# A change to a kernel

A Trainium2 kernel in raw Bass. Each change is traced through the code before it is run; then its result is given, and at the end why.

## The inputs

From the reference program:

~~~python
kernel_name = 'mk_flamingo_gated_d4_seqx_r8_b2e90d'
~~~

The reference program's inputs, by name, type and shape:

~~~text
x: float32 [8, 128, 128]
ctx_1024: float32 [8, 77, 128]
g_xattn: float32 [4]
g_ffn: float32 [4]
L0_xattn_W: float32 [128, 128]
L0_xattn_b: float32 [128]
L0_ffn_clip_x: float32 [1]
L0_ffn_clip_down: float32 [1]
L0_ffn_w_gate: float32 [352, 128]
L0_ffn_w_up: float32 [352, 128]
L0_ffn_w_down: float32 [128, 352]
L1_xattn_Wq: float32 [128, 128]
L1_xattn_bq: float32 [128]
L1_xattn_Wk: float32 [128, 128]
L1_xattn_bk: float32 [128]
L1_xattn_Wv: float32 [128, 128]
L1_xattn_bv: float32 [128]
L1_xattn_Wo: float32 [128, 128]
L1_xattn_bo: float32 [128]
L1_ffn_w_gate: float32 [512, 128]
L1_ffn_w_up: float32 [512, 128]
L1_ffn_w_down: float32 [128, 512]
L2_xattn_w_sim: float32 [384]
L2_xattn_b_sim: float32 [1]
L2_xattn_W_qv: float32 [512, 128]
L2_xattn_b_qv: float32 [128]
L2_ffn_w_gate: float32 [352, 128]
L2_ffn_w_up: float32 [352, 128]
L2_ffn_w_down: float32 [128, 352]
L3_xattn_w_q: float32 [128, 128]
L3_xattn_w_k: float32 [128, 128]
L3_xattn_w_v: float32 [128, 128]
L3_xattn_w_o: float32 [128, 128]
L3_ffn_W_in: float32 [128, 512]
L3_ffn_b_in: float32 [512]
L3_ffn_W_out: float32 [512, 128]
L3_ffn_b_out: float32 [128]
~~~

## The kernel

This version passes the check below. Parts that the changes do not touch are left out, as marked.

~~~python
from contextlib import ExitStack
import concourse.bass as bass
from concourse import mybir
F32 = mybir.dt.float32
BF16 = mybir.dt.bfloat16
ALU = mybir.AluOpType
ACT = mybir.ActivationFunctionType
AX = mybir.AxisListType
P = 128
B = 8
HB = B // 2
HT = HB * P
# ... lines 13 to 15 left out
I1 = 512
ROUND = 12582912.0
ROUND_HALVES = 6291456.0
EPS = 1e-5
QUAD = 32
GROUPS = ((0, 2), (2, 6), (6, 10))
# ... lines 22 to 27 stand in the diff
        self.e = P // heads
        self.per_quad = QUAD // self.e
        self.ub = unit_batches
        self.units = B // unit_batches
        self.cols = self.per_quad * S
        self.width = heads * S
# ... lines 34 to 41 left out
    def piece_of_scores(self, sb4, i):
        if self.ub == 2:
            half = sb4[:, :, i * self.cols:(i + 1) * self.cols]
        else:
            half = sb4[:, 2 * i:2 * i + 2, 0:self.cols]
        return half.rearrange("p j (h s) -> p j h s", s=S)
H1 = Heads(8, 2)
H3 = Heads(16, 1)
UPDATES = [2, 2, H1.units, B, 2, 2, H3.units, 3]
# ... lines 51 to 53 left out
def z_count(l, g):
    return HB * (2 * sum(k not in PLAIN for k in range(l)) + g + 1)
# ... lines 56 to 59 left out
N_PLACE1, N_PLACE3 = placements(H1), placements(H3)
def flamingo_stack(nc, x, ctx_in, g_xattn, g_ffn,
# ... lines 62 to 65 left out
    with ExitStack() as ctx:
        def sb(name, shape, dt=F32):
            return ctx.enter_context(nc.sbuf_tensor(name, shape, dt))
        def bank(name, shape=(P, 512), dt=F32):
            return ctx.enter_context(nc.psum_tensor(name, list(shape), dt))
        X = sb("X", [P, B, P])
        Z = sb("Z", [P, B, P])
        ZT = sb("ZT", [P, B, P])
        ZQ = sb("ZQ", [P, B, P])
        ZCT = sb("ZCT", [P, B, P], BF16)
        TMP = sb("TMP", [P, B, P])
        stats = sb("stats", [P, B, 6])
        meanvar = sb("meanvar", [P, B, 2])
        veps = sb("veps", [P, B])
        rstd = sb("rstd", [P, B])
        minus_half = sb("minus_half", [P, B])
# ... lines 82 to 84 left out
        ident = sb("ident", [P, P])
# ... lines 86 to 96 left out
        sig = sb("sig", [P, 2])
# ... lines 98 to 100 left out
        HC = sb("HC", [P, 4096], BF16)
        ZC = HC[:, 0:B * P].rearrange("p (b d) -> p b d", b=B)
# ... lines 103 to 119 left out
        WF0c = HC[:, 1024:1792].rearrange("p (c d) -> p c d", c=6)
# ... lines 121 to 125 left out
        WD0c = HC[:, 1792:2176]
        WD0T = sb("WD0T", [P, 3, P], BF16)
        wd0s = sb("wd0s", [P, 1])
        wd0i = sb("wd0i", [P, 1])
        wd0a = sb("wd0a", [P, 1])
        wf0a = sb("wf0a", [P, 6])
        diag = sb("diag", [P, P])
# ... lines 133 to 139 stand in the diff
        gs0 = sb("gs0", [P, 6])
        hm = sb("hm", [P, 8])
        hm1 = sb("hm1", [P, B])
        WQ1 = sb("WQ1", [P, P])
        WK1 = sb("WK1", [P, P])
# ... lines 145 to 153 left out
        hmask1 = sb("hmask1", [P, H1.per_quad])
        hmask3 = sb("hmask3", [P, H3.per_quad])
        KT1 = A2[:, 0 * B * S:1 * B * S].rearrange("p (b s) -> p b s", b=B)
        KB1 = sb("KB1", [P, B, H1.per_quad, S])
        KT3 = A2[:, 1 * B * S:2 * B * S].rearrange("p (b s) -> p b s", b=B)
        KB3 = sb("KB3", [P, B, H3.per_quad, S])
        V1 = sb("V1", [S, B, H1.n, H1.e + 1])
        V3 = sb("V3", [S, B, H3.n, H3.e + 1])
        VC1 = sb("VC1", [P, B, H1.ch, 3 * (H1.e + 1)])
        VC3 = sb("VC3", [P, B, H3.ch, 3 * (H3.e + 1)])
        QT = TMP
# ... lines 165 to 167 left out
        rcu = sb("rcu", [P, 2 * H1.n])
# ... lines 169 to 200 left out
        be = sb("be", [B, 2, P])
# ... lines 202 to 218 left out
        F4T = HC[:, :].bitcast(F32)[:, 0:2 * W4]
        WF2Q = WF2[:, :, :].rearrange("p k s -> p (k s)")
        H2T = A2[:, :].rearrange("p (b c d) -> p b c d", b=B, c=3)
        H2P = [WF1[:, :, :].rearrange("p (b c) d -> p b (c d)", b=HB),
               SG[:, 0:HB * 384].rearrange("p (b d) -> p b d", b=HB)]
# ... lines 224 to 229 stand in the diff
        bin3 = sb("bin3", [P, 4])
        WOUT = sb("WOUT", [P, 4, P])
        WOUTd = sb("WOUTd", [P, 4, P])
        wouta = sb("wouta", [P, 4])
        wouts = sb("wouts", [P, 4])
# ... lines 235 to 238 left out
        SBK = [SB4[:, i, :] for i in range(4)]
        TB = [bank(f"TB{i}") for i in range(2)]
        OB = [bank(f"OB{i}") for i in range(2)]
# ... lines 242 to 244 left out
        def signal(name):
            return ctx.enter_context(nc.semaphore(name))
# ... lines 247 to 295 left out
        s_g_pm = signal("g_pm")
        s_g_rows = signal("g_rows")
        s_gates_act = signal("gates_act")
        s_gelu = signal("gelu")
        s_gu = signal("gu")
# ... lines 301 to 328 left out
        s_ln_aggr = signal("ln_aggr")
# ... lines 330 to 338 left out
        s_rstd = signal("rstd")
# ... lines 340 to 374 left out
        s_wint = signal("wint")
# ... lines 376 to 384 left out
        s_x_ready = signal("x_ready")
        s_x_biased = signal("x_biased")
        s_xb = signal("xb")
        s_z_q = signal("z_q")
        s_z_ready = signal("z_ready")
# ... lines 390 to 396 stand in the diff
        s_zt_codes = signal("zt_codes")
        block = ctx.enter_context(nc.Block())
        @block.sync
        def _(eng):
            def load(dst, src, name):
                eng.dma_start(dst, src).then_inc(name, 16)
            def load_x(g):
                load(X[:, g * HB:(g + 1) * HB, :],
# ... lines 405 to 424 left out
            for k, w in enumerate((a3_wq, a3_wk, a3_wv, a3_wo)):
# ... lines 426 to 468 left out
            for n, (b0, b1) in enumerate(LAST):
                eng.wait_ge(s_x_ready, XR[7] + n + 1)
                eng.dma_start(out[b0:b1, :, :].rearrange("b t d -> t b d"),
                              TMP[:, b0:b1, :]).then_inc(s_out_stored, 16)
            eng.wait_ge(s_out_stored, 16 * len(LAST))
        @block.gpsimd
        def _(eng):
            v = nc.gpsimd
            steps = [0]
            def step(ins):
                steps[0] += 1
                ins.then_inc(s_pool_step, 1)
            def settle():
                eng.wait_ge(s_pool_step, steps[0])
# ... lines 483 to 493 left out
            v.tensor_copy(identb[:, :], ident[:, :]).then_inc(s_consts, 1)
            v.tensor_scalar(centre[:, :], ident[:, :], -1.0 / P, None, ALU.add).then_inc(s_centre, 1)
            v.memset(PN[:, :, S:S + 1], 1.0).then_inc(s_pn_ones, 1)
            def rsqrt(l, g):
                b = slice(g * HB, (g + 1) * HB)
                eng.wait_ge(s_ln_aggr, HB * (2 * l + g + 1))
                step(v.tensor_scalar(veps[:, b], meanvar[:, b, 1], EPS, None, ALU.add))
                settle()
                v.tensor_tensor(rstd[:, b], veps[:, b], minus_half[:, b], ALU.pow).then_inc(s_rstd, 1)
            def rsqrt_and_guard(l, g, least, name):
                b = slice(g * HB, (g + 1) * HB)
                eng.wait_ge(s_ln_aggr, HB * (2 * l + g + 1))
                step(v.tensor_scalar(vtiny[:, b], meanvar[:, b, 1], EPS, least * least, ALU.add, ALU.mult))
                settle()
                v.tensor_tensor(dtiny[:, b], vtiny[:, b], plus_half[:, b], ALU.pow).then_inc(name, 1)
                step(v.tensor_scalar(veps[:, b], meanvar[:, b, 1], EPS, None, ALU.add))
                settle()
                v.tensor_tensor(rstd[:, b], veps[:, b], minus_half[:, b], ALU.pow).then_inc(s_rstd, 1)
# ... lines 512 to 518 left out
            v.memset(SP[:, :, :].rearrange("p u (b k) -> p (u b) k", b=2)[:, :, H1.width:H1.pad], 0.0).then_inc(s_pads, 1)
            v.memset(V1[:, :, :, H1.e:H1.e + 1], 1.0).then_inc(s_v_ones, 1)
            v.memset(V3[:, :, :, H3.e:H3.e + 1], 1.0).then_inc(s_v_ones, 1)
# ... lines 522 to 531 left out
            def add_bias(row, gate, normalised):
                step(v.tensor_tensor(row[:, :], row[:, :], tg[:, gate:gate + 1].to_broadcast([P, P]), ALU.mult))
                settle()
                eng.wait_ge(s_z_ready, normalised)
                v.tensor_tensor(X[:, :, :], X[:, :, :], row[:, :].unsqueeze(1).to_broadcast([P, B, P]),
                                ALU.add).then_inc(s_x_biased, 1)
# ... lines 538 to 557 left out
            step(v.tensor_tensor(WIN[:, :, :], WINT[:, :, :], wini[:, :].unsqueeze(2).to_broadcast([P, 4, P]), ALU.mult))
# ... lines 559 to 561 left out
            for op in (ALU.add, ALU.subtract):
# ... lines 563 to 571 left out
            block_keys(H3, KT3, KB3, hmask3, s_kb3, 4)
            rsqrt(4, 0)
            rsqrt(4, 1)
            eng.wait_ge(s_ld_qv, 32)
            add_bias(bqv, 2, z_count(4, 1))
# ... lines 577 to 587 left out
                v.tensor_tensor(dst, r, m, ALU.mult).then_inc(s_f4_done, 1)
            rsqrt_and_guard(5, 1, 1e-12, s_f4_tiny)
            fp4_times_scale(1, ZQ[:, HB:B, :].rearrange("p b (k s) -> p (b k) s", s=16), HB * P // 16)
            for q in range(3):
                if q == 2:
                    eng.wait_ge(s_h_ready, 22)
# ... lines 594 to 604 stand in the diff
        @block.scalar
        def _(eng):
            act = nc.scalar.activation
            def evac(dst, src, name):
                act(dst, src, ACT.Copy).then_inc(name, 1)
            eng.wait_ge(s_consts, 1)
            flat = VC1[:, :, :, :].rearrange("p b c k -> p (b c k)")
            evac(flat, zero[:, 0:1].to_broadcast(list(flat.shape)), s_v_zero)
            def half(t, g):
                return t[:, g * HB:(g + 1) * HB, :]
            def cols(bank_, n=P, count=HB):
                return bank_[:, 0:count * n].rearrange("p (b d) -> p b d", d=n)
            def z_transposed(l, g):
                eng.wait_ge(s_zt_psum, ZTN[l] + g + 1)
                evac(half(ZT, g), cols(TB[g]), s_zt)
            def context(g):
                eng.wait_ge(s_ct_psum, g + 1)
                evac(half(CT, g), TB[g][:, 0:HB * S].rearrange("p (b s) -> p b s", s=S), s_ct)
            def tokens(g):
                eng.wait_ge(s_zt_psum, g + 1)
                evac(half(ZT, g), cols(OB[g]), s_zt)
# ... lines 626 to 630 left out
            def exponentials(g):
                eng.wait_ge(s_s_sub, g + 1)
                eng.wait_ge(s_rstd, g + 1)
                for b in range(g * HB, (g + 1) * HB):
                    act(PR[:, b, :], PR[:, b, :], ACT.Exp, scale=rstd[:, b:b + 1]).then_inc(s_a0_exp, 1)
            def first_values(g):
                eng.wait_ge(s_u0_psum, g + 1)
                evac(U0[0:S, g * HB:(g + 1) * HB, :], OB[g][0:S, :].rearrange("p (b d) -> p b d", d=P), s_u0)
# ... lines 639 to 641 left out
            def rectified(g):
                eng.wait_ge(s_a0_o, g + 1)
                act(half(TMP, g), cols(OB[g]), ACT.Relu).then_inc(s_a0_relu, 1)
# ... lines 645 to 657 left out
            act(clip_e[:, :], clips[:, :], ACT.Exp, scale=-1.0).then_inc(s_gates_act, 1)
# ... lines 659 to 682 left out
            def z_transposed_for_codes(k, banks=TB):
                for g in range(2):
                    eng.wait_ge(s_zc_psum, k + g + 1)
                    evac(half(ZT, g), cols(banks[g]), s_zt_codes)
# ... lines 687 to 694 left out
            for k in range(2):
                act(WF1r[:, 512 * k:512 * (k + 1)], WF1[:, 4 * k:4 * k + 4, :].rearrange("p c d -> p (c d)"),
                    ACT.Copy, scale=wscale[:, k:k + 1], bias=ROUND).then_inc(s_wf1_sum, 1)
# ... lines 698 to 702 left out
            act(bq1s[:, :], bq1[:, :], ACT.Copy, scale=float(H1.e) ** -0.5).then_inc(s_act_step, 1)
            for n in range(6):
# ... lines 705 to 708 left out
                eng.wait_ge(s_gu, n + 1)
                act(SG[0:r, n * HT:(n + 1) * HT], SBK[2 * (n % 2)][0:r, :],
                    ACT.Silu, scale=gs0[0:r, c:c + 1]).then_inc(s_silu, 1)
# ... lines 712 to 718 left out
                if n == 3:
                    act(WF1r[:, 1024:1536], WF1[:, 8:12, :].rearrange("p c d -> p (c d)"),
                        ACT.Copy, scale=wscale[:, 2:3], bias=ROUND).then_inc(s_wf1_sum, 1)
# ... lines 722 to 725 left out
            act(WF1c[:, :, :].rearrange("p c d -> p (c d)"), WF1r[:, 0:1536], ACT.Copy,
                bias=-ROUND).then_inc(s_wf1_code, 1)
            for n in range(6):
# ... lines 729 to 733 left out
                act(HC[0:r, n * HT:(n + 1) * HT], HQ[0:r, n * HT:(n + 1) * HT],
                    ACT.Copy, bias=-ROUND).then_inc(s_h_code, 1)
# ... lines 736 to 746 left out
            def less_mean(l, g, batches=None):
                for b in batches or range(g * HB, (g + 1) * HB):
                    eng.wait_ge(s_ln_aggr, 2 * HB * l + b + 1)
                    act(Z[:, b, :], X[:, b, :], ACT.Identity, scale=-1.0,
                        bias=meanvar[:, b, 0:1]).then_inc(s_z_ready, 1)
            def attention(l, hd, qscale, qbias, obias, units_before, early=None, between=None, behind=None):
# ... lines 753 to 755 left out
                def queries(g):
                    eng.wait_ge(s_qt_psum, 2 * (l // 4) + g + 1)
                    src = cols((TB[0] if l == 2 else SBK[1], OB[1])[g])
                    if qbias is not None:
                        eng.wait_ge(s_act_step, 1)
                        act(half(QT, g), src, ACT.Identity, bias=qbias, scale=qscale).then_inc(s_qt, 1)
                    else:
                        act(half(QT, g), src, ACT.Copy, scale=qscale).then_inc(s_qt, 1)
# ... lines 764 to 769 left out
                for k in range(hd.units + 2):
                    n = units_before + k
                    if k < hd.units:
                        if l == 6:
                            eng.wait_ge(s_rstd, 2 * l + k // HB + 1)
                        for i in range(2):
                            eng.wait_ge(s_a_sub, 2 * n + i + 1)
                            part = SP[:, k % 2, hd.piece_at(i):hd.piece_at(i) + PIECE]
                            if l == 6:
                                act(part, part, ACT.Exp, scale=rstd[:, k:k + 1]).then_inc(s_a_exp, 1)
# ... lines 780 to 805 left out
                    if l == 2 and k == 0:
                        eng.wait_ge(s_wf2_n, 1)
                        act(W2A, W2N, ACT.Abs, scale=4194304.0).then_inc(s_wf2_abs, 1)
# ... lines 809 to 813 left out
            def z_codes_transposed(g):
                eng.wait_ge(s_zc_psum, 2 + g + 1)
                evac(half(ZCT, g), TBb[g][:, 0:HT].rearrange("p (b d) -> p b d", d=P), s_zct)
            def silu1(b):
                eng.wait_ge(s_f1_gs, b // HB + 1)
                eng.wait_ge(s_gu, 6 + b + 1)
                act(SG[:, b * 512:(b + 1) * 512], SBK[2 * (b % 2)][:, :], ACT.Silu,
                    scale=gs1[:, b:b + 1]).then_inc(s_silu, 1)
            def scale1(n):
                eng.wait_ge(s_f1_cs, n + 1)
                for b in ((0, 1), (2, 3), (4, 5), (6,), (7,))[n]:
                    act(HQ[:, b * 512:(b + 1) * 512], H[:, b * 512:(b + 1) * 512], ACT.Copy,
                        scale=cs1[:, b:b + 1], bias=ROUND).then_inc(s_f1_q, 1)
            def codes1(b):
                eng.wait_ge(s_h1t_psum, b + 1)
                act(HC[:, b * 512:(b + 1) * 512], TB[b % 2][:, :], ACT.Copy,
                    bias=-ROUND).then_inc(s_h1_code_late, 1)
# ... lines 831 to 863 left out
            for g in range(2):
                eng.wait_ge(s_pt_psum, 2 + g + 1)
                evac(half(PT, g)[0:S], SBK[2 + g][0:S, :].rearrange("p (b d) -> p b d", d=P), s_pt)
            eng.wait_ge(s_kb3, B)
            for g in range(2):
                eng.wait_ge(s_hq_psum, g + 1)
                evac(half(HQT, g), cols(OB[g]), s_hqt)
            def f4_abs(n, nb):
                at = slice(n % 2 * W4, n % 2 * W4 + nb * 16)
                eng.wait_ge(s_f4_n, n + 1)
                act(F4A[:, at], F4N[:, at], ACT.Abs, scale=4194304.0).then_inc(s_f4_abs, 1)
            def silu2(batches):
                for b in batches:
                    eng.wait_ge(s_gu, 14 + b + 1)
                    act(SG[:, b * I0:(b + 1) * I0], SBK[2 * (b % 2)][:, 0:I0], ACT.Silu).then_inc(s_silu, 1)
            def h2_transposed(batches):
                for b in batches:
                    eng.wait_ge(s_h2t_psum, b + 1)
                    evac(H2T[:, b, :, :], cols(TB[b % 2], count=3), s_h2t)
            less_mean(5, 0)
            eng.wait_ge(s_wf2_psum, 1)
            evac(WF2T[:, 0:4, :], cols(SBK[2]), s_wf2t)
            eng.wait_ge(s_wf2_psum, 2)
            evac(WF2T[:, 4:6, :], cols(SBK[3], count=2), s_wf2t)
            f4_abs(0, HB * P // 16)
            less_mean(5, 1)
            eng.wait_ge(s_wf2_psum, 3)
            eng.wait_ge(s_pads, 1)
            evac(WD2T[:, 0:2, :], cols(OB[0], count=2), s_wf2t)
            evac(WD2T[0:96, 2, :], OB[0][0:96, 2 * P:3 * P], s_wf2t)
# ... lines 894 to 900 stand in the diff
            silu2(range(2, 4))
            f4_abs(2, NB4)
            silu2(range(4, 6))
            f4_abs(3, NB4)
            silu2(range(6, 8))
            f4_abs(4, NB4)
            h2_transposed(range(0, 4))
            f4_abs(5, NB4)
            nc.scalar.preload_act_table(ACT.Exp)
            h2_transposed(range(4, 6))
# ... lines 911 to 917 stand in the diff
                eng.wait_ge(s_gu, 22 + n + 1)
                act(H[:, n * HT:(n + 1) * HT], SBK[n % 4][:, :], ACT.Gelu,
                    scale=gs3[:, c:c + 1], bias=bin3[:, c:c + 1]).then_inc(s_gelu, 1)
            eng.wait_ge(s_f3_qi, 1)
            for n in range(4, 8):
                act(SG[:, n * HT:(n + 1) * HT], H[:, n * HT:(n + 1) * HT],
                    ACT.Copy, scale=qi[:, 3:4], bias=ROUND).then_inc(s_f3_q, 1)
        @block.vector
        def _(eng):
            v = nc.vector
            ts, tt, stt = v.tensor_scalar, v.tensor_tensor, v.scalar_tensor_tensor
            steps = [0]
            def step(ins):
                steps[0] += 1
                ins.then_inc(s_dve_step, 1)
                return steps[0]
            def settle():
                eng.wait_ge(s_dve_step, steps[0])
            def half(t, g):
                return t[:, g * HB:(g + 1) * HB, :]
            def hb(g):
                return slice(g * HB, (g + 1) * HB)
            def cols(bank_, n=P, count=HB):
                return bank_[:, 0:count * n].rearrange("p (b d) -> p b d", d=n)
            def absmax(dst, src, axis=AX.X):
                return v.tensor_reduce(dst, src, axis, ALU.max, apply_absolute_value=True)
            def mean_and_variance(g):
                settle()
                for b in range(g * HB, (g + 1) * HB):
                    v.bn_aggr(meanvar[:, b, :], stats[:, b, :]).then_inc(s_ln_aggr, 1)
# ... lines 948 to 955 left out
            def normalise(l, g):
                eng.wait_ge(s_rstd, 2 * l + g + 1)
                for b in range(g * HB, (g + 1) * HB):
                    ts(Z[:, b, :], X[:, b, :], meanvar[:, b, 0:1], rstd[:, b:b + 1],
                       ALU.subtract, ALU.mult).then_inc(s_z_ready, 1)
# ... lines 961 to 966 left out
            def global_max(k, src, axis):
                absmax(pm[:, 0:1], src, axis).then_inc(s_g_pm, 1)
# ... lines 969 to 981 left out
           mask[:, :], ident[:, :].rearrange("p (q h e) -> p h q e", q=4, e=hd.e), AX.XY, ALU.add).then_inc(s_hmasks, 1)
            def softmax_in(g, n):
# ... lines 984 to 986 left out
                tt(half(PR, g), cols(SBK[g], S),
                   mx[:, hb(g)].unsqueeze(2).to_broadcast([P, HB, S]), ALU.subtract).then_inc(s_s_sub, 1)
# ... lines 989 to 994 left out
            def softmax_inverse(g, done):
                eng.wait_ge(s_dve_step, done)
                return step(v.reciprocal(rc[:, hb(g)], sm[:, hb(g)]))
            def softmax_times(g, done):
                eng.wait_ge(s_dve_step, done)
# ... lines 1000 to 1003 left out
            def rounded_wd0():
# ... lines 1005 to 1007 left out
                ts(diag[:, :], ident[:, :], wd0s[:, 0:1], None, ALU.mult).then_inc(s_wf0_code, 1)
# ... lines 1009 to 1012 left out
                ts(WD0c[:, 0:I0], WD0q[:, :], ROUND, ROUND, ALU.add, ALU.subtract).then_inc(s_wf0_code, 1)
            def added0(g):
                eng.wait_ge(s_gates_act, 2)
                eng.wait_ge(s_a0_relu, g + 1)
                stt(half(X, g), half(TMP, g), tg[:, 0:1], half(X, g), ALU.mult, ALU.add).then_inc(s_x_ready, 1)
# ... lines 1018 to 1038 left out
            eng.wait_ge(s_z_ready, z_count(1, 0))
            step(absmax(pm[:, 1:2], half(Z, 0), AX.XY))
            eng.wait_ge(s_dve_step, scaled_f0)
            ts(WF0c[:, :, :], WF0q[:, :, :], ROUND, ROUND, ALU.add, ALU.subtract).then_inc(s_wf0_code, 1)
            normalise(1, 1)
            eng.wait_ge(s_z_ready, z_count(1, 1))
            step(absmax(gm2[:, 0:1], half(Z, 1), AX.XY))
            settle()
            tt(pm[:, 0:1], gm2[:, 0:1], pm[:, 1:2], ALU.max).then_inc(s_g_pm, 1)
# ... lines 1048 to 1057 left out
            for g in range(2):
                eng.wait_ge(s_zt_codes, g + 1)
# ... lines 1060 to 1063 left out
                ts(half(ZCT, g), half(ZQ, g), ROUND, None, ALU.subtract).then_inc(s_zct0, 1)
# ... lines 1065 to 1078 left out
            absmax(pm[:, 0:1], hm[:, 0:6], AX.X).then_inc(s_g_pm, 1)
            eng.wait_ge(s_wf1_sum, 6)
            ts(WF1r[:, 0:1536], WF1r[:, 0:1536], ROUND + 1.0, ROUND - 1.0, ALU.min, ALU.max).then_inc(s_wf1_round, 1)
# ... lines 1082 to 1091 left out
            def rounded(n, scaled_done):
                r = I0C[n % 3]
                eng.wait_ge(s_dve_step, scaled_done)
                ts(HQ[0:r, n * HT:(n + 1) * HT], SG[0:r, n * HT:(n + 1) * HT], -128.0, ROUND,
                   ALU.max, ALU.add).then_inc(s_f0_q, 1)
            done = scaled(0)
            for n in range(6):
# ... lines 1099 to 1102 left out
                done = after
            eng.wait_ge(s_wf0t, 4)
            for g in range(2):
# ... lines 1106 to 1109 left out
                tt(half(X, g), half(TMP, g), half(X, g), ALU.add).then_inc(s_x_ready, 1)
# ... lines 1111 to 1113 left out
            def attention(l, hd, units_before, first_half, behind, between):
                gate = l // 2
                def update(u):
# ... lines 1117 to 1121 left out
                    stt(X[:, b, :], OB[1][:, 256:256 + hd.ub * P].rearrange("p (b d) -> p b d", d=P),
                        tg[:, gate:gate + 1], X[:, b, :], ALU.mult, ALU.add).then_inc(s_x_ready, 1)
# ... lines 1124 to 1134 left out
                def maxima_and_differences(u):
# ... lines 1136 to 1141 left out
                    def top(i):
                        step(v.tensor_reduce(most(i), hd.piece_of_scores(SB4, i), AX.X, ALU.max))
                        return steps[0]
                    def less(i, top_done):
                        eng.wait_ge(s_dve_step, top_done)
                        at = hd.piece_at(i)
                        tt(SP[:, u % 2, at:at + PIECE].rearrange("p (j h s) -> p j h s", j=rows, s=S),
                           hd.piece_of_scores(SB4, i),
                           most(i).unsqueeze(3).to_broadcast([P, rows, hd.per_quad, S]),
                           ALU.subtract).then_inc(s_a_sub, 1)
# ... lines 1152 to 1155 left out
                def stats_of_unit(u):
                    eng.wait_ge(s_x_ready, XR[l] + u + 1)
                    for b in range(u * hd.ub, (u + 1) * hd.ub):
                        step(v.bn_stats(stats[:, b, :], X[:, b, :]))
                for k in range(-1, hd.units + 2):
                    if k + 1 < hd.units:
# ... lines 1162 to 1164 left out
                    if k + 1 < hd.units:
                        between(k + 1)
                    if k == hd.units:
                        first_half()
                    if 2 <= k <= hd.units:
                        divide(k - 1)
                    if k >= 2:
                        update(k - 2)
# ... lines 1173 to 1181 stand in the diff
            def weights_between(u):
                if u == 0:
                    settle()
                    step(ts(w2s, w2a, 1.0 / 6.0, 1e-12, ALU.mult, ALU.max))
                    settle()
# ... lines 1187 to 1190 left out
                if u == 1:
                    eng.wait_ge(s_winr, 1)
                    step(absmax(wina[:, :], WINT[:, :, :]))
                    eng.wait_ge(s_ld_f3, 112)
                    step(absmax(wouta[:, :], WOUT[:, :, :]))
# ... lines 1196 to 1204 left out
            def largest_z(g):
                eng.wait_ge(s_z_ready, z_count(3, g))
                return step(absmax(am1[:, hb(g)], half(Z, g)))
            def z_scale(g, done):
                eng.wait_ge(s_f1_tiny, g + 1)
                eng.wait_ge(s_dve_step, done)
                return step(stt(qd1[:, hb(g)], am1[:, hb(g)], 1.0 / 127.0, dtiny[:, hb(g)], ALU.mult, ALU.max))
            def z_inverse(g, done):
                eng.wait_ge(s_dve_step, done)
                return step(v.reciprocal(qi1[:, hb(g)], qd1[:, hb(g)]))
            def z_times(g, done):
                eng.wait_ge(s_dve_step, done)
                return step(tt(half(ZQ, g), half(Z, g), qi1[:, hb(g)].unsqueeze(2).to_broadcast([P, HB, P]), ALU.mult))
            def z_codes(g, done):
                eng.wait_ge(s_dve_step, done)
                ts(half(ZC, g), half(ZQ, g), ROUND, ROUND, ALU.add, ALU.subtract).then_inc(s_z_q, 1)
            def gate_factor1(g):
                eng.wait_ge(s_rstd, 6 + g + 1)
                b = hb(g)
                stt(gs1[:, b], qd1[:, b], wneg[:, 0:1], rstd[:, b], ALU.mult, ALU.mult).then_inc(s_f1_gs, 1)
            def limits1(g):
                eng.wait_ge(s_rstd, 6 + g + 1)
# ... lines 1227 to 1248 left out
            def guarded1(n, done):
                eng.wait_ge(s_dve_step, done)
                return step(stt(hr1[:, pieces(n)], hm1[:, pieces(n)], 1.0 / 127.0, lim1[:, pieces(n)],
                                ALU.mult, ALU.max))
            def code_scale1(n, done):
                eng.wait_ge(s_dve_step, done)
                v.reciprocal(cs1[:, pieces(n)], hr1[:, pieces(n)]).then_inc(s_f1_cs, 1)
            def codes1(b):
                eng.wait_ge(s_h1t_psum, b + 1)
                ts(HC[:, b * 512:(b + 1) * 512], TB[b % 2][:, :], ROUND, None, ALU.subtract).then_inc(s_h1_code, 1)
# ... lines 1259 to 1261 left out
            def update1(b):
                at = b % HB if b < HB + 2 else b - (HB + 2)
                bank_ = OB[1] if HB <= b < HB + 2 else OB[0]
                stt(X[:, b, :], bank_[:, at * P:(at + 1) * P], co1[:, b:b + 1], X[:, b, :],
                    ALU.mult, ALU.add).then_inc(s_x_ready, 1)
# ... lines 1267 to 1300 left out
            ts(R2T[:, :, :], CT[:, :, :], w3col[:, 2:3], w3col[:, 0:1], ALU.mult, ALU.add).then_inc(s_r2t, 1)
# ... lines 1302 to 1331 left out
            ts(be[:, 0, :], TB[0][0:B, 0:P], bm[:, 0:1], None, ALU.subtract).then_inc(s_bt_sub, 1)
# ... lines 1333 to 1342 left out
            def z_times_hq(g):
                eng.wait_ge(s_hqt, g + 1)
                tt(half(ZHT, g), half(HQT, g), half(ZT, g), ALU.mult).then_inc(s_zht, 1)
            def added_weights(g):
                for b in range(g * HB, (g + 1) * HB):
                    stt(WAD[:, b, :], WQV[:, 3, :], hcT[:, b:b + 1], WQV[:, 0, :],
                        ALU.mult, ALU.add).then_inc(s_wad, 1)
# ... lines 1350 to 1362 left out
            def fp4_top(n):
                at, src = fp4_blocks(n)
                if n < 2:
                    eng.wait_ge(s_z_ready, z_count(5, n))
# ... lines 1367 to 1369 left out
            def fp4_scale(n, done):
                at, _ = fp4_blocks(n)
                eng.wait_ge(s_dve_step, done)
# ... lines 1373 to 1378 left out
            def fp4_spread(n, done):
                eng.wait_ge(s_f4_tiny, n + 1)
                eng.wait_ge(s_dve_step, done)
                return step(stt(by_token(f4m, n), by_token(f4a, n), 1.0 / 6.0, per_token(dtiny, n),
                                ALU.mult, ALU.max))
            def fp4_z_scale(n):
                eng.wait_ge(s_rstd, 10 + n + 1)
                return step(tt(by_token(f4s, n), by_token(f4m, n), per_token(rstd, n), ALU.mult))
            def fp4_inverse(n, done):
                at, _ = fp4_blocks(n)
                eng.wait_ge(s_dve_step, done)
                return step(v.reciprocal(f4i[:, at], (f4m if n < 2 else f4s)[:, at]))
            def fp4_numbers(n, done):
                at, src = fp4_blocks(n)
                nb = at.stop - at.start
                eng.wait_ge(s_dve_step, done)
                tt(F4N[:, at.start * 16:at.stop * 16].rearrange("p (k s) -> p k s", s=16), src,
                   f4i[:, at].unsqueeze(2).to_broadcast([P, nb, 16]), ALU.mult).then_inc(s_f4_n, 1)
            def fp4_round(n, nb):
# ... lines 1398 to 1401 left out
                stt(F4N[:, at], F4A[:, at], ROUND_HALVES, F4T[:, at], ALU.max, ALU.subtract).then_inc(s_f4_r, 1)
# ... lines 1403 to 1406 left out
            def added4(g):
                eng.wait_ge(s_a2_y, g + 1)
                stt(half(X, g), cols(SBK[g]), tg[:, 2:3], half(X, g), ALU.mult, ALU.add).then_inc(s_x_ready, 1)
            def token_stats(l, b):
                return step(v.bn_stats(stats[:, b, :], X[:, b, :]))
            def added5(g):
                eng.wait_ge(s_f2_o, g + 1)
                stt(half(X, g), cols(OB[g]), tg[:, 6:7], half(X, g), ALU.mult, ALU.add).then_inc(s_x_ready, 1)
# ... lines 1415 to 1443 left out
            scale = fp4_scale(2, top)
            inverse = fp4_inverse(2, scale)
# ... lines 1446 to 1448 left out
            for q in range(1, 4):
                top = fp4_top(2 + q)
                scale = fp4_scale(2 + q, top)
                inverse = fp4_inverse(2 + q, scale)
# ... lines 1453 to 1461 left out
            for i in range(2):
                at = W4 + i * I0
                tt(H2P[1][:, 2 + i, 0:I0].rearrange("p (k s) -> p k s", s=16),
# ... lines 1465 to 1467 left out
            def second_inputs(u):
                if u == 0:
                    added5(1)
                if u == 1:
                    stats_of(6, 1, XR[6])
            def first_half_f3():
# ... lines 1474 to 1497 stand in the diff
            settle()
            global_max(3, hm[:, :], AX.X)
            step(ts(qs[:, 3:4], gm[:, 3:4], 1e-8, 1.0 / 32767.0, ALU.max, ALU.mult))
            settle()
            v.reciprocal(qi[:, 3:4], qs[:, 3:4]).then_inc(s_f3_qi, 1)
            eng.wait_ge(s_f3_qi, 1)
            def code3(n):
                ts(HQ[:, n * HT:(n + 1) * HT], SG[:, n * HT:(n + 1) * HT], ROUND, None,
                   ALU.subtract).then_inc(s_f3_code, 1)
            def scaled3(n):
                return step(ts(SG[:, n * HT:(n + 1) * HT], H[:, n * HT:(n + 1) * HT], qi[:, 3:4], ROUND,
                               ALU.mult, ALU.add))
            done = scaled3(0)
            for n in range(4):
                after = scaled3(n + 1) if n < 3 else None
                eng.wait_ge(s_dve_step, done)
                code3(n)
                done = after
# ... lines 1516 to 1521 left out
            for n, (b0, b1) in enumerate(LAST):
                eng.wait_ge(s_f3_o, n + 1)
                stt(TMP[:, b0:b1, :], cols((OB[0], OB[1], TB[0])[n], count=b1 - b0), hscale[:, 1:2], XB[:, b0:b1, :], ALU.mult, ALU.add).then_inc(s_x_ready, 1)
        @block.tensor
        def _(eng):
            mm = nc.tensor.matmul
            tr = nc.tensor.transpose
            def half(t, g):
                return t[:, g * HB:(g + 1) * HB, :]
            def halves(g):
                return [(i, g * HB + i) for i in range(HB)]
            def keep_busy(n, bank_):
                for _ in range(n):
                    mm(bank_[:, :], identb[:, :], identb[:, :].unsqueeze(1).to_broadcast([P, 4, P]),
                       start=True, stop=True)
            eng.wait_ge(s_consts, 1)
            keep_busy(4, OB[1])
            def transpose_z(l, g, n, src=None, name=s_z_ready, sig=s_zt_psum, banks=TB):
                eng.wait_ge(name, n)
                for i, b in halves(g):
                    last = tr(banks[g][:, i * P:(i + 1) * P], (src or Z)[:, b, :], ident[:, :])
                last.then_inc(sig, 1)
# ... lines 1544 to 1580 left out
            mm(SBK[0][:, P:2 * P], W0[:, :], centre[:, :], start=True, stop=True).then_inc(s_w0t_psum, 1)
# ... lines 1582 to 1619 left out
            def global_max(k):
                eng.wait_ge(s_g_pm, k + 1)
# ... lines 1622 to 1627 left out
            mm(SBK[2][:, 0:3], ones[:, :], wsum[:, :], start=True, stop=True).then_inc(s_wf1_mean, 1)
# ... lines 1629 to 1642 left out
            for g in range(2):
                eng.wait_ge(s_zt_codes, g + 1)
                values_of(WV1[:, :], OB[g], g)
            def transpose_wd0():
# ... lines 1647 to 1651 left out
                mm(TB[1][:, 256:256 + P], ones[:, :], diag[:, :], start=True, stop=True).then_inc(s_wf0_psum, 1)
# ... lines 1653 to 1655 left out
            for n in range(6):
# ... lines 1657 to 1668 left out
                mm(SBK[2 * (n % 2) + 1][0:r, :], WF0T[:, 3 + c, 0:r], rhs, start=True, stop=True).then_inc(s_gu, 1)
# ... lines 1670 to 1700 left out
            def attention(l, hd, wq, wo, kb, kname, vc, vname, vcount, units_before, x_before, behind=None):
# ... lines 1702 to 1721 left out
                if l == 2:
                    eng.wait_ge(s_x_ready, XR[2])
                    mm(OB[0][:, 0:P], ones[0:1, :], bout[:, :], start=True, stop=True).then_inc(s_tbo_psum, 1)
# ... lines 1725 to 1815 left out
            def transpose_z_codes(g):
                eng.wait_ge(s_z_q, g + 1)
                eng.wait_ge(s_a_te, 3 * H1.units)
                for i, b in halves(g):
                    last = tr(TBb[g][:, i * P:(i + 1) * P], ZC[:, b, :], identb[:, :])
                last.then_inc(s_zc_psum, 1)
# ... lines 1822 to 1824 left out
            def gate_up1(batches):
                for b in batches:
                    if b == 0:
                        eng.wait_ge(s_a_sub, 2 * H1.units)
# ... lines 1829 to 1834 left out
                    mm(SBK[2 * (b % 2) + 1][:, :], ZCT[:, b, :], WF1T[:, 4:8, :].rearrange("p c d -> p (c d)"),
                       start=True, stop=True).then_inc(s_gu, 1)
# ... lines 1837 to 1852 left out
            def down1(b):
                if b == 0:
                    eng.wait_ge(s_a_on, H1.units)
# ... lines 1856 to 1914 left out
            tr(TB[0][0:B, 0:P], mxc[:, :], ident[:, :]).then_inc(s_bt_row, 1)
# ... lines 1916 to 1919 left out
            tr(TB[1][:, 0:B], bt[:, :], ident[0:B, 0:B]).then_inc(s_bt_col, 1)
# ... lines 1921 to 1962 left out
            for b in range(B):
# ... lines 1964 to 1980 left out
                mm(SBK[2 * (b % 2) + 1][:, 2 * P:I0], ZT[:, b, :], WF2T[:, 5, 0:96], start=True, stop=True).then_inc(s_gu, 1)
# ... lines 1982 to 1989 left out
            eng.wait_ge(s_wint, 1)
            def last_of_f2(b):
# ... lines 1992 to 2005 left out
                for c in range(3):
                    last = tr(TB[b % 2][:, c * P:(c + 1) * P], H2P[b // HB][:, b % HB, c * P:(c + 1) * P], ident[:, :])
# ... lines 2008 to 2015 left out
                down2(B - 1)
            eng.wait_ge(s_w3q, 1)
            attention(6, H3, W3T[:, 0, :], W3T[:, 3, :], KB3, s_kb3, VC3, s_vc3_placed, 16 * N_PLACE3,
                      H1.units, XR[6], end_of_f2)
            eng.wait_ge(s_a_sub, 2 * (H1.units + H3.units))
# ... lines 2021 to 2039 stand in the diff
            keep_busy(7, SBK[0])
            eng.wait_ge(s_x_ready, XR[7])
            for c in range(4):
                eng.wait_ge(s_f3_code, c + 1)
                if c == 0:
                    eng.wait_ge(s_f3_qi, 1)
                for i in range(HB):
                    last = mm(OB[0][:, i * P:(i + 1) * P], HQ[:, c * HT + i * P:c * HT + (i + 1) * P],
# ... lines 2048 to 2050 left out
            for i in range(HB):
                for c in range(4):
                    at = (4 + c) * HT + i * P
                    last = mm((OB[1], TB[0])[i // 2][:, i % 2 * P:(i % 2 + 1) * P], HQ[:, at:at + P], WOUTd[:, c, :],
# ... lines 2055 to 2077 left out
~~~

## The check

Each version is built for the chip and then run in the instruction-level simulator with its race detector on. The run must end, and the outputs must be finite and agree with the reference within bounds. A version can fail by a data race, a semaphore race, a deadlock, NaN or inf, wrong values, a read of memory that it has not written, or a refusal by the build. The simulator fills memory that was never written with NaN and refuses most reads of bytes that still belong to an earlier tile. The race detector takes semaphore waits and drains, with what follows from them, as order. Queue order serves between TensorE's matmuls and transposes, except in the row-tile case below; on another engine it does not order a compute instruction's write after an earlier compute instruction's read, whatever the distance. It also counts as data races, when nothing orders them, two engines on one PSUM bank and 32-partition quadrant, reads included; two matmuls from different row tiles of one tiling mode into one bank and quadrant; and two Pool instructions in which different Q7 cores both read or both write the same 16 partitions, the cores being counted from each operand's start partition. A wait on an engine's compute instruction covers its earlier compute instructions. Most reads of SBUF or PSUM bytes last written under another tensor's name are refused, padding included.

## Change 1, to the kernel above

~~~diff
--- before.py
+++ after.py
@@ -22,6 +22,7 @@
 NCH = 10
 LAST = ((0, HB), (HB, HB + 2), (HB + 2, B))
 PIECE = 8 * S
+PARTS7 = ((HB, HB + 2), (HB + 2, HB + 3), (HB + 3, B))
 class Heads:
     def __init__(self, heads, unit_batches):
         self.n = heads
@@ -133,7 +134,7 @@
         wd0row = sb("wd0row", [P, P])
         pm = sb("pm", [P, 2])
         gm = sb("gm", [P, 4])
-        gm2 = sb("gm2", [P, 1])
+        gm2 = sb("gm2", [P, 3])
         qs = sb("qs", [P, 4])
         qi = sb("qi", [P, 4])
         hscale = sb("hscale", [P, 2])
@@ -224,6 +225,13 @@
         WIN = sb("WIN", [P, 4, P])
         gs3 = sb("gs3", [P, 4])
         WINT = sb("WINT", [P, 4, P])
+        WINTC = WINT[:, :, :].rearrange("p c d -> p (c d)").bitcast(BF16)[:, 0:4 * P].rearrange("p (c d) -> p c d", c=4)
+        Z16 = HC[:, 2 * B * P:3 * B * P].bitcast(mybir.dt.int16)
+        ZLOW = Z16.bitcast(mybir.dt.uint8).rearrange("p (n two) -> p n two", two=2)[:, :, 0]
+        ZHIGH = Z16.bitcast(mybir.dt.int8).rearrange("p (n two) -> p n two", two=2)[:, :, 1]
+        ZLC = HC[:, 0:B * P]
+        ZHC = HC[:, B * P:2 * B * P]
+        away = sb("away", [P, 1])
         wina = sb("wina", [P, 4])
         wins = sb("wins", [P, 4])
         wini = sb("wini", [P, 4])
@@ -390,7 +398,10 @@
         s_zc_psum = signal("zc_psum")
         s_zct = signal("zct")
         s_zct0 = signal("zct0")
-        s_zct3 = signal("zct3")
+        s_z16 = signal("z16")
+        s_z_low = signal("z_low")
+        s_z_high = signal("z_high")
+        s_z_away = signal("z_away")
         s_zht = signal("zht")
         s_zt = signal("zt")
         s_zt_psum = signal("zt_psum")
@@ -594,11 +605,16 @@
                     v.memset(H2P[1][:, :, I0:384], 0.0).then_inc(s_pads, 1)
                 b = 2 * q % HB
                 fp4_times_scale(2 + q, H2P[q // 2][:, b:b + 2, 0:I0].rearrange("p b (k s) -> p b k s", s=16), NB4)
-            for l in range(6, 8):
-                rsqrt(l, 0)
-                rsqrt(l, 1)
+            rsqrt(6, 0)
+            rsqrt(6, 1)
+            rsqrt(7, 0)
+            for b0, b1 in PARTS7:
+                eng.wait_ge(s_ln_aggr, HB * 14 + b1)
+                step(v.tensor_scalar(veps[:, b0:b1], meanvar[:, b0:b1, 1], EPS, None, ALU.add))
+                settle()
+                v.tensor_tensor(rstd[:, b0:b1], veps[:, b0:b1], minus_half[:, b0:b1], ALU.pow).then_inc(s_rstd, 1)
+            eng.wait_ge(s_gelu, 2)
             eng.wait_ge(s_x_ready, XR[7])
-            eng.wait_ge(s_z_ready, z_count(7, 1))
             eng.wait_ge(s_tbo, 1)
             v.tensor_tensor(XB[:, :, :], X[:, :, :],
                             tbo[:, :].unsqueeze(1).to_broadcast([P, B, P]), ALU.add).then_inc(s_xb, 1)
@@ -894,7 +910,7 @@
             evac(W3T[:, 0, :], OB[0][:, 3 * P:4 * P], s_w3q)
             z_transposed(5, 0)
             eng.wait_ge(s_win_psum, 1)
-            evac(WINT[:, :, :], cols(OB[1]), s_wint)
+            evac(WINTC, cols(OB[1]), s_wint)
             f4_abs(1, HB * P // 16)
             silu2(range(0, 2))
             z_transposed(5, 1)
@@ -911,7 +927,8 @@
             attention(6, H3, float(H3.e) ** -0.5, None, None, H1.units,
                       behind=lambda: h2_transposed(range(6, 8)))
             nc.scalar.preload_act_table(ACT.Gelu)
-            z_transposed_for_codes(4)
+            eng.wait_ge(s_z16, 1)
+            act(ZHC[:, 0:HT], ZHIGH[:, 0:HT], ACT.Copy, scale=256.0).then_inc(s_z_high, 1)
             eng.wait_ge(s_f3_gs, 1)
             for n in range(8):
                 g, c = divmod(n, 4)
@@ -1173,9 +1190,14 @@
                         stats_of_unit(k - 2)
                         if (k - 1) * hd.ub == HB:
                             mean_and_variance(0)
+                        if l == 6 and k - 2 > HB:
+                            settle()
+                            for b in ((HB, HB + 1), (HB + 2,), (HB + 3,))[k - 3 - HB]:
+                                v.bn_aggr(meanvar[:, b, :], stats[:, b, :]).then_inc(s_ln_aggr, 1)
                     if k == hd.units:
                         behind()
-                mean_and_variance(1)
+                if l == 2:
+                    mean_and_variance(1)
             eng.wait_ge(s_ld_f2, 80)
             step(absmax(w2a, WF2[:, :, :]))
             normalise(2, 1)
@@ -1474,24 +1496,52 @@
                 normalise(7, 0)
                 eng.wait_ge(s_z_ready, z_count(7, 0))
                 step(absmax(pm[:, 1:2], half(Z, 0), AX.XY))
-            attention(6, H3, H1.units, first_half_f3, lambda: None, second_inputs)
-            normalise(7, 1)
-            eng.wait_ge(s_z_ready, z_count(7, 1))
-            step(absmax(gm2[:, 0:1], half(Z, 1), AX.XY))
-            settle()
-            tt(pm[:, 0:1], gm2[:, 0:1], pm[:, 1:2], ALU.max).then_inc(s_g_pm, 1)
+            def normalised7(n):
+                b0, b1 = PARTS7[n]
+                eng.wait_ge(s_rstd, 15 + n + 1)
+                for b in range(b0, b1):
+                    ts(Z[:, b, :], X[:, b, :], meanvar[:, b, 0:1], rstd[:, b:b + 1],
+                       ALU.subtract, ALU.mult).then_inc(s_z_ready, 1)
+            def largest7(n):
+                b0, b1 = PARTS7[n]
+                eng.wait_ge(s_z_ready, z_count(7, 0) + b1 - HB)
+                step(absmax(gm2[:, n:n + 1], Z[:, b0:b1, :], AX.XY))
+            def fifth_and_sixth():
+                normalised7(0)
+                largest7(0)
+            attention(6, H3, H1.units, first_half_f3, fifth_and_sixth, second_inputs)
+            last = B - 1
+            eng.wait_ge(s_ln_aggr, HB * 14 + B)
+            ts(TMP[:, last, :], X[:, last, :], meanvar[:, last, 0:1], None, ALU.subtract).then_inc(s_z_away, 1)
+            eng.wait_ge(s_z_away, 1)
+            step(absmax(away[:, 0:1], TMP[:, last, :]))
+            normalised7(1)
+            largest7(1)
+            settle()
+            step(tt(gm2[:, 0:1], gm2[:, 0:1], gm2[:, 1:2], ALU.max))
+            settle()
+            step(tt(pm[:, 1:2], gm2[:, 0:1], pm[:, 1:2], ALU.max))
+            settle()
+            eng.wait_ge(s_rstd, 18)
+            stt(pm[:, 0:1], away[:, 0:1], rstd[:, last:B], pm[:, 1:2], ALU.mult, ALU.max).then_inc(s_g_pm, 1)
+            normalised7(2)
             global_max_everywhere(2)
             step(ts(qs[:, 2:3], gm[:, 2:3], 1e-8, 1.0 / 32767.0, ALU.max, ALU.mult))
             settle()
             step(v.reciprocal(qi[:, 2:3], qs[:, 2:3]))
             settle()
-            for g in range(2):
-                eng.wait_ge(s_zt_codes, 2 + g + 1)
-                step(ts(half(ZQ, g), half(ZT, g), qi[:, 2:3], ROUND, ALU.mult, ALU.add))
-            settle()
-            for g in range(2):
-                ts(half(ZT, g), half(ZQ, g), ROUND, None, ALU.subtract).then_inc(s_zct3, 1)
+            def codes7(g):
+                eng.wait_ge(s_zc_psum, 4 + 2 * g + 1)
+                ts(Z16[:, g * HT:(g + 1) * HT], TB[g][:, :], qi[:, 2:3], None, ALU.mult).then_inc(s_z16, 1)
+            def low_bytes(g):
+                eng.wait_ge(s_z16, g + 1)
+                v.tensor_copy(ZLC[:, g * HT:(g + 1) * HT], ZLOW[:, g * HT:(g + 1) * HT]).then_inc(s_z_low, 1)
+            codes7(0)
             ts(gs3[:, :], wins[:, :], qs[:, 2:3], None, ALU.mult).then_inc(s_f3_gs, 1)
+            low_bytes(0)
+            codes7(1)
+            low_bytes(1)
+            ts(ZHC[:, HT:2 * HT], ZHIGH[:, HT:2 * HT], 256.0, None, ALU.mult).then_inc(s_z_high, 1)
             for n in range(8):
                 eng.wait_ge(s_gelu, n + 1)
                 step(absmax(hm[:, n:n + 1], H[:, n * HT:(n + 1) * HT]))
@@ -2021,19 +2071,29 @@
             eng.wait_ge(s_a_on, H1.units + H3.units)
             eng.wait_ge(s_a_te, 3 * (H1.units + H3.units))
             transpose_z(7, 0, z_count(7, 0), sig=s_zc_psum)
-            keep_busy(16, SBK[0])
-            transpose_z(7, 1, z_count(7, 1), sig=s_zc_psum)
+            def transpose_last(b0, b1):
+                eng.wait_ge(s_z_ready, z_count(7, 0) + b1 - HB)
+                for b in range(b0, b1):
+                    last = tr(TB[1][:, (b - HB) * P:(b - HB + 1) * P], Z[:, b, :], ident[:, :])
+                last.then_inc(s_zc_psum, 1)
+            keep_busy(10, SBK[0])
+            transpose_last(HB, HB + 3)
             keep_busy(2, SBK[0])
             global_max(2)
-            keep_busy(5, SBK[0])
+            transpose_last(HB + 3, B)
+            keep_busy(8, SBK[0])
             for n in range(8):
                 g, c = divmod(n, 4)
-                if c == 0:
-                    eng.wait_ge(s_zct3, g + 1)
                 if n >= 4:
                     eng.wait_ge(s_gelu, n - 3)
-                mm(SBK[n % 4][:, :], WINT[:, c, :], half(ZT, g).rearrange("p b t -> p (b t)"),
-                   start=True, stop=True).then_inc(s_gu, 1)
+                for k, (codes, done) in enumerate(((ZLC, s_z_low), (ZHC, s_z_high))):
+                    if c == 0:
+                        eng.wait_ge(done, g + 1)
+                    last = mm(SBK[n % 4][:, :], WINTC[:, c, :], codes[:, g * HT:(g + 1) * HT],
+                              start=(k == 0), stop=(k == 1))
+                last.then_inc(s_gu, 1)
+                if n < 7:
+                    keep_busy(1, OB[1])
             eng.wait_ge(s_gelu, 8)
             keep_busy(4, SBK[0])
             global_max(3)
~~~

### Trace

**Step 1. The hunks in order.**
- `PARTS7` is added: batches (4,6), (6,7), (7,8).
- `gm2` grows from [P,1] to [P,3].
- `WINTC` is a bf16 view of the first half of WINT. `Z16` is HC[2048:3072] as int16, and `ZLOW`/`ZHIGH` are its bytes. `ZLC` is HC[0:1024], `ZHC` is HC[1024:2048]. `away` is [P,1].
- `s_zct3` goes; `s_z16`, `s_z_low`, `s_z_high`, `s_z_away` come.
- Pool: rstd for layer 7's second half comes in three parts; the XB add waits `s_gelu` 2 instead of `s_z_ready`.
- Scalar: WINT's evacuation goes to `WINTC`; the transposed-codes evacuation is replaced by one ACTIVATE into `ZHC[:, 0:HT]`.
- Vector: per-part bn_aggr in attention 6, per-part normalisation, `away` maximum, int16 codes straight from TB, byte splitting.
- Tensor: TB[1] transposes in two pieces, paired bf16 matmuls, fillers into OB[1].

**Step 2. Does `s_ln_aggr` keep its counts?** H3 has 8 units, so k runs from -1 to 9. At k=5, `(k - 1) * hd.ub == HB` aggregates 0..3, bringing the count to 60. At k=7 the index `k - 3 - HB` is 0 and batches 4,5 give 62. At k=8 batch 6 gives 63, and at k=9 batch 7 gives 64. Pool waits `HB * 14 + b1`, which is 62, 63, 64. Attention 2 still runs `mean_and_variance(1)`. The counts agree.

**Step 3. `s_rstd` and `s_z_ready`.** `rsqrt(7, 0)` makes `s_rstd` 15, and the parts make 16, 17, 18. `normalised7(n)` waits `15 + n + 1`. `fifth_and_sixth` runs at k=8, after the aggregation of 4,5 at k=7, so no cycle arises. `largest7(0)` and `largest7(1)` wait z_count(7,0)+2 and +3; the tensor queue waits +3 and +4. All these layer-7 `s_z_ready` increments come from the vector engine in sequence.

Do the rstd rewrites meet old readers? Columns 4,5 are read by the Exp of units 4,5, and the aggregate count 62 follows `update(5)`, which depends on those. The same holds for columns 6 and 7.

**Step 4. `away` and TMP.** `QT = TMP`, so is `TMP[:, last, :]` still being read? Its write follows `s_ln_aggr` 64, hence the last update, which follows the tensor work that used the queries. `s_z_away` is waited before the absmax, two settles precede the use of `gm2` and `pm`, and `s_rstd` 18 precedes `rstd[:, last:B]` as scalar. gm2 column 2 is never written and never read. This is sound.

**Step 5. Global maximum 2 and deadlock.** Vector raises `s_g_pm`, then runs `normalised7(2)`, then needs the tensor result. Tensor runs `transpose_last(HB, HB + 3)`, then `global_max(2)`, then waits +4 for the last transpose. No cycle: `normalised7(2)` needs only rstd 18 from Pool. The bank used inside `global_max` is left out.

**Step 6. `s_zc_psum`.** Layer 7 used to end at 6; it now passes 5, 6 and 7. `codes7(0)` waits 5 (TB[0]) and `codes7(1)` waits 4+2+1 = 7 (TB[1] complete). Vector reads TB[0] while the tensor engine writes TB[1], which are separate banks.

**Step 7. Operands and bytes.** Z16 takes z·qi up to 32767 in magnitude, which fits int16. The low byte is 0..255 and the high byte times 256 is a small integer times a power of two, both exact in bf16. Low + 256·high restores the code, and `start=(k == 0)` accumulates the pair in one bank. The VectorE and ScalarE operands here may be any 1- or 2-byte dtype in SBUF; the Trainium skill's SBUF page says a 1-byte dtype may start anywhere. Z16, ZLC and ZHC are all views of HC, so the name stays the same. F4T covers HC's front, but its use ends before the feed-forward result that precedes attention 6. The width of the WIN codes stands on left-out lines, so bf16 exactness of WINTC is not settled here.

**Step 8. Fillers in OB[1] and XB.** Attention 6's last read of OB[1] is `update(7)`, before the z count that the tensor engine awaits. The later output matmuls are on the same queue. `s_gelu` 2 implies the tensor matmuls for n=0,1 and hence all normalisations and transposes, so it covers the removed `s_z_ready` wait.

**Step 9. `s_z16` and `s_z_low`.** Both are raised by the vector engine only. `low_bytes(0)` waits 1, `low_bytes(1)` waits 2, and the tensor queue waits `s_z_low` at g+1. One source each, in order.

**Step 10. `s_z_high`: who raises it?** The scalar engine does so in `act(ZHC[:, 0:HT], ZHIGH[:, 0:HT], ACT.Copy, scale=256.0).then_inc(s_z_high, 1)`, after `eng.wait_ge(s_z16, 1)`. The vector engine does so in `ts(ZHC[:, HT:2 * HT], ZHIGH[:, HT:2 * HT], 256.0, None, ALU.mult).then_inc(s_z_high, 1)`. The tensor queue waits `done, g + 1`: 1 at n=0 for the first half, 2 at n=4.

Is the vector increment held behind the scalar one? From `codes7(0)` the vector queue runs gs3, `low_bytes(0)` (wait `s_z16` 1), `codes7(1)` (wait `s_zc_psum` 7, raised by the tensor engine), `low_bytes(1)` (wait `s_z16` 2), then the increment. None of these waits names a semaphore raised by the scalar ACTIVATE. `s_zc_psum` 7 comes from transposes that depend on z only, with no link to the ACTIVATE. The scalar queue also has `preload_act_table(ACT.Gelu)` ahead of its wait.

So the two increments are unordered. With the vector one first, the wait for 1 at n=0 is met while `ZHC[:, 0:HT]` is unwritten, and the matmul would read old HC bytes. The architecture page of the Trainium skill says engines run in parallel and synchronise only through semaphores, so program likelihood gives no order.

**Step 11. Is the wait shielded by something else on the tensor queue?** Before it stands `s_z_low` ≥ 1, raised by `low_bytes(0)`, which says nothing of the scalar engine. `s_gelu` is waited only from n=4. At n=4 the value 2 needs both increments, which is fine. Only the wait for 1 is ambiguous.

**Step 12. Weighing.** On the likely timing the scalar ACTIVATE finishes first, since the vector engine has several instructions to run meanwhile, so values would come out right and the data race need not show. The semaphore fault exists on every schedule, because two engines' unordered increments can satisfy one wait. The other doubts (bf16 width of WINTC, the bank in `global_max`) rest on unseen lines. The forecast is a report of a semaphore race on `s_z_high`, with a data race on `ZHC` as the next possibility.

Verdict before the run: it fails with a semaphore race (chance of passing: 7 in 100).

### Result

The version failed with a semaphore race.

~~~text
SemaphoreRace: DVE (I-1694) increments semaphore 250:z_high from 1 to 2 and is not ordered after PE (I-3084)'s wait for it >= 1, which can be met by Activation (I-796) (incremented it to 1) and also by this update: on hardware the wait may pass after either.
~~~

## Trying a fix

Step 10 found this fault. Semaphore 250:z_high has two unordered sources, Activation (I-796) and DVE (I-1694), and PE (I-3084) waits for 1. The repair must order the DVE increment behind the Activation one; a wait on the vector queue does so without another semaphore.

~~~diff
--- before.py
+++ after.py
@@ -1542,4 +1542,5 @@
             codes7(1)
             low_bytes(1)
+            eng.wait_ge(s_z_high, 1)
             ts(ZHC[:, HT:2 * HT], ZHIGH[:, HT:2 * HT], 256.0, None, ALU.mult).then_inc(s_z_high, 1)
             for n in range(8):
~~~

With the wait, the increment from 1 to 2 follows the scalar one that the tensor wait for 1 counts, so that wait has one source. No cycle is expected: the scalar ACTIVATE needs only `s_z16` 1, which `codes7(0)` raises earlier on the vector queue. The counts stay the same. The remaining risk is a second fault that this one hid, in the value range of `WINTC` or in a bank used on a left-out line; it weighs less than the ordering argument. Chance of passing: 84 in 100.

The patched version passed the check.

The run confirms that the wait leaves no race, deadlock or wrong value that the check reports; the patched version was not run on a chip. It cures the fault and gives up the overlap of the vector write of `ZHC[:, HT:2 * HT]` with the scalar one. A semaphore of its own for the vector half would also do, as would ordering the vector increment behind the tensor wait for 1, so the try's "must" is too strict. The forecast's "needs only `s_z16` 1" is too narrow: the ACTIVATE also follows the scalar queue's attention 6.

## Why change 1 failed

The rule comes from the check's semaphore race: an increment that a wait does not count, and by which that wait could also be met, must be ordered after that wait, or after the increments that it counted. Before the change both increments of `s_zct3` came from the vector queue, in order.

A chip could be harmed: the architecture page of the Trainium skill orders engines only by semaphores, so had the vector increment come first, the n=0 matmul could read stale `ZHC[:, 0:HT]`. That order was not run.

The trace in hindsight. Steps 10 and 11 decided it, and they hold; step 11 rightly confined the ambiguity to the wait for 1. Recounting `s_ln_aggr` (60, 62, 63, 64), `s_rstd` (15 to 18) and `s_zc_psum` (5, 6, 7) agrees with steps 2, 3 and 6.

Step 7's claim about the end of `F4T`'s use, and its open question of the width of `WINTC`, rest on left-out lines, as does the bank in `global_max` in step 5. The patched version keeps these, so the simulator shows no failure there; the chip is not settled by that. The data race on `ZHC` named as next possibility was not reported; the patched version removes its cause.

To carry over. When a change splits the production of one buffer between two engines, check whether both raise the same semaphore and whether a wait for the lower value can be met by either; give each engine its own semaphore and wait on each, or order the second increment behind the first or behind the wait for the lower value.
